# A change to a kernel

A Trainium2 kernel in raw Bass. Each change is traced through the code before it is run; then its result is given, and at the end why.

## The inputs

From the reference program:

~~~python
kernel_name = 'mk_adaln_d1_jaxref_r8_0cb672'
_drawn_inputs = setup_inputs
def setup_inputs(seed: int=0):
    np.random.seed(seed)
    _w = jnp.asarray
    def _L0_attn_setup():
        import jax, jax.numpy as jnp
        import numpy as np
        HEADS = 8
        BLOCK = 32
        key = jax.random.key(seed)
        ks = jax.random.split(key, 4)
        b, n, d, f = (4, 512, 128, 128)
        x = jax.random.normal(ks[0], (b, n, d), dtype=jnp.float32)
        w_qkv = jax.random.normal(ks[1], (3 * d, d), dtype=jnp.float32) * d ** (-0.5)
        w_out = jax.random.normal(ks[2], (d, d), dtype=jnp.float32) * d ** (-0.5)
        b_out = jnp.zeros((d,), dtype=jnp.float32)
        proj = jax.random.normal(ks[3], (HEADS, d // HEADS, f), dtype=jnp.float32) * (d // HEADS) ** (-0.5)
        return {'x': x, 'w_qkv': w_qkv, 'w_out': w_out, 'b_out': b_out, 'proj': proj}
    _L0_attn_in = _L0_attn_setup()
    def _L0_ffn_setup():
        import jax, jax.numpy as jnp
        import numpy as np
        E, D, F, GATE_DIM = (8, 128, 512, 16)
        B, T = (2, 256)
        key = jax.random.key(seed)
        ks = jax.random.split(key, 7)
        s = 0.02
        return {'hidden_states': jax.random.normal(ks[0], (B, T, D), dtype=jnp.float32), 'w_red': jax.random.normal(ks[1], (D, GATE_DIM), dtype=jnp.float32) * s, 'wg': jax.random.normal(ks[2], (E, GATE_DIM), dtype=jnp.float32), 'w1': jax.random.normal(ks[3], (E, D, F), dtype=jnp.float32) * s, 'b1': jax.random.normal(ks[4], (E, F), dtype=jnp.float32) * s, 'w2': jax.random.normal(ks[5], (E, F, D), dtype=jnp.float32) * s, 'b2': jax.random.normal(ks[6], (E, D), dtype=jnp.float32) * s}
    _L0_ffn_in = _L0_ffn_setup()
    _L0_c = _w((lambda *s: np.random.randn(*s).astype(np.float32) * 0.05)(4, 128))
    _L0_wmod = _w((lambda *s: np.random.randn(*s).astype(np.float32) * 0.05)(128, 6 * 128) * 128 ** (-0.5))
    _d = {'L0_attn_x': _L0_attn_in['x'], 'L0_attn_w_qkv': _L0_attn_in['w_qkv'], 'L0_attn_w_out': _L0_attn_in['w_out'], 'L0_attn_b_out': _L0_attn_in['b_out'], 'L0_attn_proj': _L0_attn_in['proj'], 'L0_ffn_w_red': _L0_ffn_in['w_red'], 'L0_ffn_wg': _L0_ffn_in['wg'], 'L0_ffn_w1': _L0_ffn_in['w1'], 'L0_ffn_b1': _L0_ffn_in['b1'], 'L0_ffn_w2': _L0_ffn_in['w2'], 'L0_ffn_b2': _L0_ffn_in['b2'], 'L0_c': _L0_c, 'L0_wmod': _L0_wmod}
    _x0 = _d['L0_attn_x']
    _d['L0_attn_x'] = jax.random.normal(jax.random.fold_in(jax.random.key(seed), 1), (4, 1024, 128), dtype=_x0.dtype)
    del _x0
    return _d
def setup_inputs(seed=0):
    import zlib
    import numpy as np
    out = dict(_drawn_inputs(seed))
    spreads = {'L0_attn_b_out': (0.0, 0.341)}
    factors = {'L0_attn_proj': 8.0,
     'L0_ffn_w_red': 8.0,
     'L0_ffn_wg': 8.0,
     'L0_ffn_w1': 8.0,
     'L0_ffn_b1': 8.0,
     'L0_ffn_w2': 8.0,
     'L0_ffn_b2': 23.641}
    for name, (base, spread) in spreads.items():
        noise = np.random.default_rng([zlib.crc32(name.encode()), seed]).standard_normal(out[name].shape)
        drawn = base * np.exp(spread * noise) if base else spread * noise
        out[name] = jnp.asarray(drawn.astype(out[name].dtype))
    for name, factor in factors.items():
        out[name] = (out[name] * factor).astype(out[name].dtype)
    return out
~~~

## The kernel

This version passes the check below. Parts that the changes do not touch are left out, as marked.

~~~python
from contextlib import ExitStack
import concourse.bass as bass
from concourse import mybir
P = 128
ALU = mybir.AluOpType
ACT = mybir.ActivationFunctionType
AX = mybir.AxisListType
F32 = mybir.dt.float32
F32R = mybir.dt.float32r
BF16 = mybir.dt.bfloat16
I32 = mybir.dt.int32
EPS = 1e-5
def adaln_kernel(nc, x, w_qkv, w_out, b_out, proj, w_red, wg, w1, b1_t, w2, b2, c_cols, wmod, out):
    B, N, D = x.shape
# ... lines 15 to 17 left out
    T = B * N
    NT = T // P
    TG = 4
    GT = TG * P
    NG = T // GT
    GB_ = N // GT
    BLK = 32
    NC = P // BLK
    VW = HD + 1
    HH = H // 2
    FC = F // P
# ... lines 29 to 34 stand in the diff
    BODY = HEAD + (SLOTS - 1 - HEAD) // RING * RING
    R = 3 * D + 1
    assert D == P and FEAT == P and H * HD == P and HH == NC and 2 * HD == BLK
    xf = x.rearrange("b n d -> (b n) d")
    of = out.rearrange("b n d -> (b n) d")
    sorted_rows = nc.dram_tensor("sorted_rows", [DUMMY + P, R], F32, kind="Internal").ap()
    ctx = ExitStack()
    with ctx:
        def sb(name, shape, dt=F32):
            return ctx.enter_context(nc.sbuf_tensor(name, shape, dt))
        def sem(name):
            return ctx.enter_context(nc.semaphore(name))
        x_all = sb("x_all", [P, NT, D])
# ... lines 48 to 55 left out
        wo_g = sb("wo_g", [P, B, P])
        bout_bc = sb("bout_bc", [P, D])
        wmod_sb = sb("wmod_sb", [P, 6 * D])
        cT = sb("cT", [P, B])
        ecT = sb("ecT", [P, B])
        siluT = sb("siluT", [P, B])
# ... lines 62 to 69 stand in the diff
        wg_sq = sb("wg_sq", [E, GD])
        wg_n = sb("wg_n", [E, 4])
        wg_u = sb("wg_u", [E, GD])
        wgT = sb("wgT", [GD, E])
        w_gate = sb("w_gate", [P, E])
# ... lines 75 to 78 left out
        before = sb("before", [P, P], BF16)
# ... lines 80 to 82 left out
        ids = sb("ids", [P, NT])
        pad_rec = sb("pad_rec", [P, R])
# ... lines 85 to 97 left out
        phi = sb("phi", [P, 4, 2, GT])
        a_sb = sb("a_sb", [P, 2, HH, TG, BLK])
        vbd = sb("vbd", [P, TG, H, NC, VW])
        den = sb("den", [P, TG * NC])
        rden = sb("rden", [P, TG * NC])
# ... lines 103 to 114 stand in the diff
        lge = sb("lge", [P, TG, E])
        lgs = sb("lgs", [P, TG])
        score = sb("score", [P, TG])
        cand = sb("cand", [P, TG, E])
        cmax = sb("cmax", [P, TG])
        pick = sb("pick", [P, TG, E], BF16)
        carry = sb("carry", [P, E])
# ... lines 122 to 138 stand in the diff
        endt = sb("endt", [P, 2, E])
        skip = sb("skip", [P, E])
        past = sb("past", [P, SLOTS, E])
        hop = sb("hop", [P, SLOTS, E])
        expf = sb("expf", [P, 2, SLOTS])
        rowf = sb("rowf", [P, 2, SLOTS])
        region0 = sb("region0", [P, E])
        tiles128 = sb("tiles128", [P, NT])
        slot_no = sb("slot_no", [P, SLOTS])
        exp_i = sb("exp_i", [P, SLOTS], I32)
        row_i = sb("row_i", [P, SLOTS], I32)
        carry_i = sb("carry_i", [P, E], I32)
        rin = sb("rin", [P, RING, R])
# ... lines 152 to 158 left out
        tok = sb("tok", [P, RING], I32)
# ... lines 160 to 166 left out
        l_attn = sem("l_attn"); l_mod = sem("l_mod"); l_c = sem("l_c"); l_gate = sem("l_gate"); l_x0 = sem("l_x0"); l_x = sem("l_x")
        l_exp = sem("l_exp")
        c_pool = sem("c_pool"); c_dve = sem("c_dve"); c_mix = sem("c_mix"); c_exp = sem("c_exp"); set_silu = sem("set_silu")
        p_mix = sem("p_mix"); p_cols = sem("p_cols"); p_wv = sem("p_wv"); p_rows = sem("p_rows"); p_turn = sem("p_turn"); p_gate = sem("p_gate")
        set_khi = sem("set_khi"); set_mix = sem("set_mix"); set_cols = sem("set_cols"); set_wv = sem("set_wv"); set_rows = sem("set_rows")
        set_mod = sem("set_mod"); c_mod = sem("c_mod"); set_turn = sem("set_turn"); set_gate = sem("set_gate"); set_wg = sem("set_wg")
        set_perm = sem("set_perm"); c_wg = sem("c_wg"); c_wgr = sem("c_wgr"); set_wog = sem("set_wog"); set_bout = sem("set_bout")
# ... lines 174 to 184 stand in the diff
        f_out = [sem(f"f_out{b}") for b in range(RING)]
        block = ctx.enter_context(nc.Block())
        def pad_region(eng, e):
            row = eng.value_load(carry_i[0:1, e:e + 1], min_val=e * REGION, max_val=e * REGION + T)
            eng.dma_start(sorted_rows[bass.ds(row, P), :], pad_rec[:, :]).then_inc(s_tail, 16)
        @block.sync
        def _(sp):
            sp.dma_start(wqkv_sb[:, :, :], w_qkv.rearrange("(j r) d -> r j d", j=3)).then_inc(l_attn, 16)
            sp.dma_start(proj_bd[:, 0, :], proj.rearrange("h k f -> (h k) f")).then_inc(l_attn, 16)
            xt = xf.rearrange("(t p) d -> p t d", p=P)
            sp.dma_start(x_all[:, 0:TG, :], xt[:, 0:TG, :]).then_inc(l_x0, 16)
            sp.dma_start(cT[:, :], c_cols).then_inc(l_c, 16)
            sp.dma_start(wmod_sb[:, :], wmod).then_inc(l_mod, 16)
            sp.dma_start(wo_sb[:, :], w_out).then_inc(l_gate, 16)
            sp.dma_start(bout_bc[:, :], b_out.rearrange("(a d) -> a d", a=1).partition_broadcast(P)).then_inc(l_gate, 16)
            sp.dma_start(wred_sb[:, :], w_red).then_inc(l_gate, 16)
            sp.dma_start(wg_sb[:, :], wg).then_inc(l_gate, 16)
            sp.dma_start(x_all[:, TG:NT, :], xt[:, TG:NT, :]).then_inc(l_x, 16)
            by_expert = w1b2[:, :].rearrange("p (e f) -> p e f", e=E)
            sp.dma_start(by_expert[:, :, 0:F], w1.rearrange("e d f -> d e f")).then_inc(l_exp, 16)
            sp.dma_start(w2_sb[:, :].rearrange("p (e c d) -> p e c d", e=E, c=FC),
                         w2.rearrange("e (c p) d -> p e c d", p=P)).then_inc(l_exp, 16)
            sp.dma_start(b1_cols[:, :], b1_t).then_inc(l_exp, 16)
# ... lines 208 to 230 stand in the diff
            def reload_slot(s, b):
                sp.wait_ge(f_yd, s - RING + 1)
                load_slot(s, b)
            for s, row in enumerate(first_rows):
                sp.dma_start(rin[:, s, :], sorted_rows[bass.ds(row, P), :]).then_inc(f_in[s], 16)
            with sp.Fori(RING, WHOLE - RING + 1, RING) as s:
# ... lines 237 to 241 left out
        def _(pool):
            g_ = nc.gpsimd
            g_.memset(ident[:, :], 0.0).then_inc(c_pool, 1)
            g_.memset(ones_b[:, :], 1.0).then_inc(c_pool, 1)
            g_.memset(blk_mask[:, :, :], 1.0).then_inc(c_pool, 1)
            g_.memset(neg_half[:, :], -0.5)
            g_.iota(tiles128[:, :], [[P, NT]], base=0, channel_multiplier=0, allow_small_or_imprecise_dtypes=True)
            g_.iota(region0[:, :], [[REGION, E]], base=0, channel_multiplier=0, allow_small_or_imprecise_dtypes=True)
            g_.iota(slot_no[:, :], [[1, SLOTS]], base=0, channel_multiplier=0, allow_small_or_imprecise_dtypes=True)
            g_.iota(rev[:, :], [[-1, E]], base=E, channel_multiplier=0, allow_small_or_imprecise_dtypes=True)
            g_.iota(ids[:, :], [[P, NT]], base=0, channel_multiplier=1,
                    allow_small_or_imprecise_dtypes=True).then_inc(c_pool, 1)
            pool.wait_ge(c_pool, 4)
            g_.affine_select(out=ident[:, :], in_=ident[:, :], compare_op=ALU.not_equal, fill=1.0,
                             base=0, pattern=[[-1, P]], channel_multiplier=1).then_inc(c_pool, 1)
            g_.affine_select(out=before[:, :], in_=ones_b[:, :], compare_op=ALU.is_gt, fill=0.0,
                             base=0, pattern=[[1, P]], channel_multiplier=-1).then_inc(c_pool, 1)
            g_.affine_select(out=blk_mask[:, :, :], in_=blk_mask[:, :, :], compare_op=ALU.is_ge, fill=0.0,
                             base=0, pattern=[[-BLK, NC], [0, VW]], channel_multiplier=1).then_inc(c_pool, 1)
            pool.wait_ge(c_pool, 7)
            g_.affine_select(out=blk_mask[:, :, :], in_=blk_mask[:, :, :], compare_op=ALU.is_ge, fill=0.0,
                             base=BLK - 1, pattern=[[BLK, NC], [0, VW]], channel_multiplier=-1).then_inc(c_pool, 1)
            pool.wait_ge(l_attn, 32)
            g_.affine_select(out=proj_bd[:, 1:H, :], in_=proj_bd[:, 0:1, :].broadcast_to([P, H - 1, FEAT]),
# ... lines 266 to 268 left out
            g_.affine_select(out=proj_bd[:, :, :], in_=proj_bd[:, :, :], compare_op=ALU.is_ge, fill=0.0,
                             base=HD - 1, pattern=[[HD, H], [0, FEAT]], channel_multiplier=-1).then_inc(c_pool, 1)
            def rsqrt(out, in_, done):
                n = in_.shape[0]
                g_.tensor_tensor(out, in_, neg_half[0:n, 0:in_.shape[1]], ALU.pow).then_inc(done, 1)
            def norm1_apply(g):
                pool.wait_ge(l_x, 16)
                pool.wait_ge(s_ln1, 3 * g + 3)
                rsqrt(ln1_rs[:, :], ln1_ve[:, :], s_rs1)
                g_.tensor_tensor(xc[:, :, :], x_all[:, bass.ds(g * TG, TG), :], ln1_mv[:, :, 0:1].broadcast_to([P, TG, D]),
                                 ALU.subtract).then_inc(s_xc, 1)
                pool.wait_ge(s_rs1, g + 1)
                pool.wait_ge(s_xc, g)
                pool.wait_ge(s_xt, g)
                g_.tensor_tensor(xn[:, :, :], xc[:, :, :], ln1_rs[:, :].unsqueeze(2).broadcast_to([P, TG, D]),
                                 ALU.mult).then_inc(s_xn, 1)
            pool.wait_ge(s_ln1, 3)
            rsqrt(ln1_rs[:, :], ln1_ve[:, :], s_rs1)
            def setup_rows():
                pool.wait_ge(set_mod, 1)
                pool.wait_ge(set_turn, 1)
                g_.tensor_tensor(wo_g[:, :, :], woT[:, :].unsqueeze(1).broadcast_to([P, B, P]), mod_bc[:, :, 0, :],
# ... lines 291 to 293 left out
                g_.tensor_tensor(mod_bc[:, :, 0, :], mod_bc[:, :, 0, :],
                                 bout_bc[:, :].unsqueeze(1).broadcast_to([P, B, D]), ALU.mult).then_inc(set_bout, 1)
            def wait_then(s, value):
                pool.wait_ge(s, value)
                pool.sem_inc(seq_pool, 1)
            def residual_base(g, first):
# ... lines 300 to 304 left out
                g_.tensor_tensor(xb[:, :, :], x_all[:, bass.ds(g * TG, TG), :],
                                 mod_bc[:, bass.ds(g // GB_, 1), 0, :].broadcast_to([P, TG, D]), ALU.add).then_inc(s_xb, 1)
            def split_lo(g):
                pool.wait_ge(s_hi, g + 1)
                g_.tensor_tensor(hT_lo[:, bass.ds(g % 2, 1), :].rearrange("p a n -> p (a n)"), hT[:, :],
                                 hT_hi[:, bass.ds(g % 2, 1), :].rearrange("p a n -> p (a n)").bitcast(F32), ALU.subtract).then_inc(s_lo, 1)
            def norm2_scale(g, first):
                pool.wait_ge(s_rs2, g + 1)
                pool.wait_ge(s_nh, g + 1)
                g_.tensor_tensor(h2[:, :, :], h2[:, :, :], ln2_rs[:, :].unsqueeze(2).broadcast_to([P, TG, D]), ALU.mult).then_inc(s_nm, 1)
# ... lines 315 to 360 stand in the diff
                    build_scale(g - 2, firstp2)
                if prev:
                    pool.wait_ge(s_ln2, 3 * g)
                    rsqrt(ln2_rs[:, :], ln2_ve[:, :], s_rs2)
            split_lo(0)
# ... lines 366 to 373 stand in the diff
            residual_base(NG - 1, False)
            scatter(NG - 3)
            pool.wait_ge(s_ln2, 3 * NG)
            rsqrt(ln2_rs[:, :], ln2_ve[:, :], s_rs2)
            build_scale(NG - 2, False)
            scatter(NG - 2)
            build_scale(NG - 1, False)
            scatter(NG - 1)
            def put(s, b):
                wait_then(f_yd, s + 1)
                g_.indirect_dma_start(out=of[:, :], out_offset=bass.IndirectOffsetOnAxis(ap=tok[:, b:b + 1], axis=0),
                                      in_=yo[:, b, :], in_offset=None, bounds_check=T - 1,
                                      oob_is_err=False).then_inc(f_out[b], 16)
            with pool.Fori(0, WHOLE - RING + 1, RING) as s:
# ... lines 388 to 394 left out
        def _(act):
# ... lines 396 to 400 left out
            def exp_head(g, h, between):
                act.wait_ge(s_x, 2 * (H * g + h + 1))
                if not (isinstance(g, int) and g == 0 and h < 2):
                    act.wait_ge(s_phi, 2 * (H * g + h - 1))
                nc.scalar.activation(ebuf[:, h % 2, :, :], x_ps[h % 2], ACT.Relu, scale=-1.0).then_inc(s_neg, 1)
                between()
                act.wait_ge(s_neg, H * g + h + 1)
# ... lines 408 to 414 left out
            def keep_hT(g, first):
# ... lines 416 to 418 left out
                else:
                    act.wait_ge(s_v, g)
                    act.wait_ge(s_lo, g)
                nc.scalar.activation(hT[:, :], t_ps, ACT.Identity, bias=modT[:, 0, bass.ds(g, 1)],
                                     scale=modT[:, 1, bass.ds(g, 1)]).then_inc(s_ht, 1)
            def keep_v(g, first):
# ... lines 425 to 427 left out
                nc.scalar.copy(vals[:, :, :, :].rearrange("p t h d -> p (t h d)"), t_ps).then_inc(s_vs, 1)
            def keep_h2T(g):
                act.wait_ge(s_h2t, g + 1)
                nc.scalar.copy(h2T[:, :, :].rearrange("p t d -> p (t d)"), t_ps if is_last(g) else m_ps).then_inc(s_h2ts, 1)
            def keep_logits(g):
                act.wait_ge(s_lg, g + 1)
                if not (isinstance(g, int) and g == 0):
                    act.wait_ge(s_lgd, g)
                nc.scalar.copy(lg_sb[:, :, :].rearrange("p t e -> p (t e)"), (ps[:, 6, :] if is_last(g) else m_ps)[:, 0:TG * E]).then_inc(s_lgs, 1)
# ... lines 437 to 439 left out
            def step(g, now, prev, prev2, nxt, first=False, first2=False):
                for h in range(H):
                    def older():
                        if h < 2 and prev:
                            keep_a(g - 1, h + 6, first2)
                        if h >= 2 and now:
                            keep_a(g, h - 2, first)
                    if h == 3 and prev2:
                        keep_h2T(g - 2)
                    if h == 4 and prev2:
                        keep_logits(g - 2)
                    if now:
                        exp_head(g, h, older)
                    else:
                        older()
                    if h == 0 and now:
                        keep_v(g, first)
                    if h == 5 and prev2:
                        gate_exp(g - 2)
                    if h == 5 and nxt:
                        keep_hT(g + 1, False)
# ... lines 461 to 463 left out
            step(0, True, False, False, True, first=True)
            step(1, True, True, False, True, first2=True)
            with act.Fori(2, NG - 1) as g:
                step(g, True, True, True, True)
            step(NG - 1, True, True, True, False)
# ... lines 469 to 474 left out
            act.wait_ge(s_table, 1)
# ... lines 476 to 481 left out
            def gelu(s, b):
                e = act.value_load(exp_i[0:1, bass.ds(s, 1)], min_val=0, max_val=E - 1)
                for j in range(FC // 2):
                    act.wait_ge(f_h, 2 * s + j + 1)
                    for i in range(2):
                        c_ = 2 * j + i
                        last = nc.scalar.activation(gT[:, b, c_, :], h_ps[b][:, j, i * P:(i + 1) * P], ACT.Gelu,
                                                    bias=b1_cols[:, bass.ds(e * FC + c_, 1)])
                last.then_inc(f_g, 1)
            act.wait_ge(s_table, 2)
            act.wait_ge(l_exp, 64)
            keep_in(0, 0)
            with act.Fori(0, WHOLE - RING + 1, RING) as s:
# ... lines 495 to 502 left out
        def _(pe):
            mm = nc.tensor.matmul
            def keep_busy(n, bank):
                for _ in range(n):
                    mm(bank, ones_b[:, :], ones_b[:, :].unsqueeze(1).broadcast_to([P, 4, P]), start=True, stop=True)
# ... lines 508 to 514 left out
            def turn_xn(g, first):
                pe.wait_ge(s_xn, g + 1)
                if not first:
                    pe.wait_ge(s_vs, g)
# ... lines 519 to 525 left out
            for j in range(2):
                last = mm(ps[:, 6, 8 * j:8 * j + B], wmod_sb[:, j * D:(j + 1) * D], siluT[:, :], start=True, stop=True)
# ... lines 528 to 548 left out
            def feats(g, h):
                if h == 0:
                    pe.wait_ge(s_lo, g + 1)
                if isinstance(g, int) and g == 0 and h < 2:
                    pe.wait_ge(set_mix, h + 1)
                hi, lo = (part[:, bass.ds(g % 2, 1), :].rearrange("p a n -> p (a n)") for part in (hT_hi, hT_lo))
                for j in range(2):
                    if not (isinstance(g, int) and g == 0 and h < 2):
# ... lines 557 to 560 left out
            def scores(g, h):
                pe.wait_ge(s_phi, 2 * (H * g + h + 1))
                if not (isinstance(g, int) and g == 0 and h == 0):
                    pe.wait_ge(s_asb, H * g + h)
                for t in range(TG):
                    for c_ in range(NC):
                        at = t * P + c_ * BLK
                        last = mm(a_ps[c_ * BLK:(c_ + 1) * BLK, t * BLK:(t + 1) * BLK],
                                  phi[:, h % 4, 1, at:at + BLK], phi[:, h % 4, 0, at:at + BLK], start=True, stop=True)
# ... lines 570 to 580 left out
            def project_out(g, bank=m_ps):
                pe.wait_ge(s_ot, g + 1)
                pe.wait_ge(set_wog, 1)
                for t in range(TG):
                    last = mm(bank[:, t * P:(t + 1) * P], oT[:, t, :], wo_g[:, bass.ds(g // GB_, 1), :].rearrange("p a d -> p (a d)"),
                              start=True, stop=True)
                last.then_inc(s_y, 1)
            def values(g):
                if isinstance(g, int) and g == 0:
# ... lines 590 to 594 left out
            def turn_h2(g, bank=m_ps):
                pe.wait_ge(s_h2, g + 1)
                for t in range(TG):
                    last = nc.tensor.transpose(bank[:, t * P:(t + 1) * P], h2m_of(g)[:, t, :], ident[:, :])
# ... lines 599 to 613 left out
            def step(g, prev, prev2, nxt):
                for h in range(H):
                    feats(g, h)
                    if h == 0:
                        values(g)
                    if h == 3 and prev2:
                        gate(g - 2)
                    if h == 5 and prev:
                        if prev2:
                            pe.wait_ge(s_lgs, g - 1)
                        project_out(g - 1)
                    if h == 7 and prev2:
                        pe.wait_ge(s_x2, g)
                        rank(g - 2)
                    if h < 2 and prev:
                        scores(g - 1, h + 6)
                    if h >= 2:
                        scores(g, h - 2)
                    if isinstance(g, int) and g == 0:
                        if h < B:
                            setup_rows(h)
                        if h == 5:
                            setup_turns()
                        if h == 7:
                            setup_gate()
                    if h == 0 and prev:
                        if isinstance(g, int) and g == 1:
                            pe.wait_ge(set_gate, 1)
                        apply_values(g - 1, 0, isinstance(g, int) and g == 1)
                    if h == 2 and prev2:
                        if not (isinstance(g, int) and g == 2):
                            pe.wait_ge(s_pos, g - 2)
                        pe.wait_ge(s_x2, g - 1)
                        turn_h2(g - 2)
                    if h == 2 and prev:
                        apply_values(g - 1, 1, False)
                    if h == 5 and nxt:
# ... lines 651 to 657 stand in the diff
                scores(NG - 1, H - 2 + half)
                keep_busy(5, x_ps[0][:, 0, :])
                apply_values(NG - 1, half, False)
            pe.wait_ge(s_pos, NG - 2)
            turn_h2(NG - 2)
# ... lines 663 to 665 left out
            pe.wait_ge(s_lgs, NG - 1)
# ... lines 667 to 671 left out
            pe.wait_ge(s_pos, NG - 1)
# ... lines 673 to 685 left out
            def expert_of(s):
                return pe.value_load(exp_i[0:1, bass.ds(s, 1)], min_val=0, max_val=E - 1)
            def outer(s, b, e):
                if not (isinstance(s, int) and s < 2):
                    pe.wait_ge(f_s, 2 * (s - 2) + 1)
                pe.wait_ge(f_g, s + 1)
                for c_ in range(FC):
                    last = mm(ps[:, 6 + b % 2, 0:D], gT[:, b % 2, c_, :], w2_sb[:, bass.ds(e * (FC * D) + c_ * D, D)],
# ... lines 694 to 696 left out
            pe.wait_ge(s_table, 2)
            pe.wait_ge(l_exp, 64)
            pe.wait_ge(s_pos, NG)
# ... lines 700 to 710 left out
            with pe.Fori(HEAD, BODY - RING + 1, RING) as s:
# ... lines 712 to 719 left out
        def _(dve):
            v = nc.vector
            v.memset(pad_rec[:, 0:3 * D], 0.0)
            v.memset(pad_rec[:, 3 * D:R], float(T)).then_inc(c_dve, 1)
            def norm1_stats(g, tiles, first):
# ... lines 725 to 728 left out
                for t in tiles:
                    last = v.bn_stats(ln1_st[:, t, :], x_all[:, bass.ds(g * TG + t, 1), :].rearrange("p a d -> p (a d)"))
                if TG - 1 in tiles:
                    last.then_inc(s_ln1, 1)
            def norm1_moments(g):
                dve.wait_ge(s_ln1, 3 * g + 1)
                dve.sem_inc(seq_dve, 1)
# ... lines 736 to 741 left out
            def split_hi(g, first):
# ... lines 743 to 745 left out
                v.tensor_copy(hT_hi[:, bass.ds(g % 2, 1), :].rearrange("p a n -> p (a n)"), hT[:, :]).then_inc(s_hi, 1)
# ... lines 747 to 755 left out
            dve.wait_ge(s_rs1, 1)
# ... lines 757 to 765 left out
            for i in range(2):
# ... lines 767 to 770 left out
                if i == 0:
                    dve.wait_ge(p_cols, 1)
                    v.tensor_copy(modT[:, 0, :].rearrange("p (b r) -> p b r", b=B), ps[:, 6, 0:B].unsqueeze(2).broadcast_to([P, B, GB_]))
                    v.tensor_scalar(modT[:, 1, :].rearrange("p (b r) -> p b r", b=B), ps[:, 6, 8:8 + B].unsqueeze(2).broadcast_to([P, B, GB_]),
# ... lines 775 to 782 left out
            v.tensor_copy(silu_bc[:, :, :], siluT[:, :].unsqueeze(2).broadcast_to([P, B, P])).then_inc(set_silu, 1)
            v.tensor_copy(carry[:, :], region0[:, :]).then_inc(s_cr, 1)
            v.tensor_copy(vbd[:, :, :, :, HD:VW].rearrange("p t h c o -> p (t h) (c o)"),
                          blk_mask[:, :, 0].unsqueeze(1).broadcast_to([P, TG * H, NC])).then_inc(c_dve, 1)
            def setup_rows(b):
                dve.wait_ge(p_rows, b + 1)
                v.tensor_copy(mod_bc[:, b, :, :].rearrange("p j d -> p (j d)"), m_ps).then_inc(set_rows, 1)
# ... lines 790 to 801 left out
            rows = mod_bc[:, :, 0:4:3, :]
            def setup_mod_a():
                dve.wait_ge(set_rows, B)
                v.tensor_scalar(signs[:, :, :, :], rows, 0.0, 2.0, ALU.is_ge, ALU.mult)
                for j in range(2):
                    last = v.scalar_tensor_tensor(out=mags[:, :, j, :], in0=rows[:, :, j, :], scalar=-1.0, in1=rows[:, :, j, :],
                                                  op0=ALU.mult, op1=ALU.max)
                last.then_inc(c_mod, 1)
            def setup_mod_b():
                v.tensor_scalar(mod_bc[:, :, 2, :], mod_bc[:, :, 2, :], 1.0, None, ALU.add)
                dve.wait_ge(c_mod, 1)
                v.tensor_scalar(mags[:, :, :, :], mags[:, :, :, :], 0.25, None, ALU.max).then_inc(c_mod, 1)
                dve.wait_ge(c_mod, 2)
                for j in range(2):
                    last = v.scalar_tensor_tensor(out=rows[:, :, j, :], in0=signs[:, :, j, :], scalar=-1.0, in1=mags[:, :, j, :],
# ... lines 817 to 826 left out
            def features(g, h):
                if not (isinstance(g, int) and g == 0 and h < 4):
                    dve.wait_ge(s_a, H * g + h - 3)
                for j in range(2):
                    dve.wait_ge(s_exp, 2 * (H * g + h) + j + 1)
                    v.scalar_tensor_tensor(out=phi[:, h % 4, j, :], in0=x_ps[h % 2][:, j, :], scalar=0.0,
                                           in1=ebuf[:, h % 2, j, :], op0=ALU.max, op1=ALU.add).then_inc(s_phi, 1)
            def keep_values(g, c, first):
                dve.wait_ge(s_vs, g + 1)
# ... lines 836 to 849 left out
            def normalise_out(g, half):
                dve.wait_ge(s_nrm, 2 * (2 * g + half) + 2)
                v.tensor_tensor(o_sb[:, :, half, :], o3[:, :, 0:HD], rden[:, :].unsqueeze(2).broadcast_to([P, TG * NC, HD]),
                                ALU.mult).then_inc(s_on, 1)
            def turn_o(g, first):
                dve.wait_ge(s_on, 2 * g + 2)
                if not first:
                    dve.wait_ge(s_y, g)
                v.transpose(oT[:, :, :].rearrange("p t s -> p (t s)"), o_sb[:, :, :, :].rearrange("p u s d -> p (u s d)")).then_inc(s_ot, 1)
# ... lines 859 to 866 stand in the diff
                for t in range(TG):
                    last = v.bn_stats(ln2_st[:, t, :], x2_of(g)[:, t, :])
                last.then_inc(s_ln2, 1)
            def norm2_moments(g):
                dve.wait_ge(s_ln2, 3 * g + 1)
                dve.sem_inc(seq_dve, 1)
# ... lines 873 to 877 left out
            def norm2_center(g, tiles, first):
                if not first:
                    dve.wait_ge(s_h2, g)
                for t in tiles:
                    last = v.scalar_tensor_tensor(out=h2[:, t, :], in0=x2_of(g)[:, t, :], scalar=ln2_mv[:, t, 0:1],
                                                  in1=mod_bc[:, bass.ds(g // GB_, 1), 2, :].rearrange("p a d -> p (a d)"),
                                                  op0=ALU.subtract, op1=ALU.mult)
                if TG - 1 in tiles:
                    last.then_inc(s_nh, 1)
            def norm2_scale_last():
                dve.wait_ge(s_rs2, NG)
                dve.wait_ge(s_nh, NG)
                v.tensor_tensor(h2[:, :, :], h2[:, :, :], ln2_rs[:, :].unsqueeze(2).broadcast_to([P, TG, D]), ALU.mult).then_inc(s_nm, 1)
                dve.wait_ge(s_nm, NG)
                v.tensor_tensor(h2m_of(NG - 1), h2[:, :, :], mod_bc[:, B - 1:B, 1, :].broadcast_to([P, TG, D]),
                                ALU.add).then_inc(s_h2, 1)
            def route_max(g):
                dve.wait_ge(s_lgs, g + 1)
                v.tensor_reduce(top[:, :], lg_sb[:, :, :], AX.X, ALU.max).then_inc(s_rt, 1)
            def route_below(g):
                dve.wait_ge(s_rt, 3 * g + 1)
                v.tensor_tensor(lgd[:, :, :], lg_sb[:, :, :], top[:, :].unsqueeze(2).broadcast_to([P, TG, E]), ALU.subtract).then_inc(s_lgd, 1)
            def route_first(g):
                dve.wait_ge(s_lgd, g + 1)
                v.scalar_tensor_tensor(out=cand[:, :, :], in0=lgd[:, :, :], scalar=0.0,
                                       in1=rev[:, :].unsqueeze(1).broadcast_to([P, TG, E]), op0=ALU.is_ge, op1=ALU.mult).then_inc(s_rt, 1)
# ... lines 904 to 906 left out
                v.tensor_tensor(pick[:, :, :], cand[:, :, :], cmax[:, :].unsqueeze(2).broadcast_to([P, TG, E]),
                                ALU.is_equal).then_inc(s_pick, 1)
            def score_sum(g):
                dve.wait_ge(s_ex, g + 1)
                v.tensor_reduce(lgs[:, :], lge[:, :, :], AX.X, ALU.add).then_inc(s_gs, 1)
            def score_inverse(g, first):
                dve.wait_ge(s_gs, g + 1)
                if not first:
                    dve.wait_ge(s_gbs, g)
                v.reciprocal(score[:, :], lgs[:, :]).then_inc(s_sc, 1)
            def position_rows(g):
                dve.wait_ge(s_rk, g + 1)
                dve.wait_ge(s_cr, g + 1)
                v.tensor_tensor(posf[:, :, :], m_ps[:, 0:TG * E].rearrange("p (t e) -> p t e", e=E),
                                carry[:, :].unsqueeze(1).broadcast_to([P, TG, E]), ALU.add).then_inc(s_ps, 1)
            def position_own(g):
                dve.wait_ge(s_ps, 2 * g + 1)
                v.tensor_tensor(carry[:, :], m_ps[:, TG * E:(TG + 1) * E], carry[:, :], ALU.add).then_inc(s_cr, 1)
                v.tensor_tensor(posr3[:, :, :], posf[:, :, :], pick[:, :, :], ALU.mult).then_inc(s_ps, 1)
            def position_sum(g):
                dve.wait_ge(s_ps, 2 * g + 2)
# ... lines 928 to 936 stand in the diff
                    if isinstance(g, int) and g == 0:
                        if h == 0:
                            setup_norms()
                        if h < B:
# ... lines 941 to 950 left out
                    if h == 0:
                        if prev:
                            normalise_sum(g - 1, 0)
                        if nxt:
                            norm1_stats(g + 1, range(TG // 2), False)
                        if prev:
                            normalise_inverse(g - 1, 0)
                        if nxt:
                            norm1_stats(g + 1, range(TG // 2, TG), False)
                        if prev:
                            normalise_out(g - 1, 0)
                    if h == 2:
                        if prev:
                            normalise_sum(g - 1, 1)
                        if nxt:
                            norm1_moments(g + 1)
                        if prev:
                            normalise_inverse(g - 1, 1)
                        if nxt:
                            norm1_variance(g + 1)
                        if prev:
# ... lines 972 to 976 left out
                    if h == 4:
                        if prev2:
                            route_max(g - 2)
                        keep_values(g, 2, first)
                        if prev2:
                            route_below(g - 2)
                        keep_values(g, 3, first)
                        if prev2:
                            route_first(g - 2)
                    if h == 5 and prev:
                        residual(g - 1)
                    if h == 5 and nxt:
                        split_hi(g + 1, False)
                    if h == 6:
                        if prev2:
                            score_sum(g - 2)
                        if prev:
                            norm2_stats(g - 1)
                        if prev2:
                            score_inverse(g - 2, firstp2)
                        if prev:
                            norm2_moments(g - 1)
                    if h == 7:
                        if prev2:
                            position_rows(g - 2)
                        if prev:
                            norm2_center(g - 1, range(0, 1), firstp)
                        if prev2:
                            position_own(g - 2)
                        if prev:
                            norm2_center(g - 1, range(1, 2), firstp)
                        if prev2:
                            position_sum(g - 2)
                        if prev:
                            norm2_center(g - 1, range(2, TG), firstp)
                        if prev2:
                            position_out(g - 2, firstp2)
# ... lines 1014 to 1020 stand in the diff
                normalise_sum(NG - 1, half)
                normalise_inverse(NG - 1, half)
                normalise_out(NG - 1, half)
            turn_o(NG - 1, False)
# ... lines 1025 to 1047 left out
            v.tensor_copy(carry_i[:, :], carry[:, :]).then_inc(s_table, 1)
            position_out(NG - 1, False)
            v.tensor_tensor(cnt[:, :], carry[:, :], region0[:, :], ALU.subtract).then_inc(s_tab, 1)
            dve.wait_ge(s_tab, 1)
            v.tensor_tensor(full[:, :, :], cnt[:, :].unsqueeze(2).broadcast_to([P, E, NT]),
                            tiles128[:, :].unsqueeze(1).broadcast_to([P, E, NT]), ALU.is_gt).then_inc(s_tab, 1)
            dve.wait_ge(s_tab, 2)
            v.tensor_reduce(nt[:, :], full[:, :, :], AX.X, ALU.add).then_inc(s_tab, 1)
            dve.wait_ge(s_tab, 3)
            v.tensor_scalar(skip[:, :], nt[:, :], -float(P), float(REGION), ALU.mult, ALU.add)
            v.tensor_copy(endt[:, 0, :], nt[:, :]).then_inc(s_tab, 1)
            src, n = 0, 4
            for sh in (1, 2, 4):
                dve.wait_ge(s_tab, n)
                v.tensor_copy(endt[:, 1 - src, 0:sh], endt[:, src, 0:sh])
                v.tensor_tensor(endt[:, 1 - src, sh:E], endt[:, src, sh:E], endt[:, src, 0:E - sh], ALU.add).then_inc(s_tab, 1)
                src, n = 1 - src, n + 1
            dve.wait_ge(s_tab, 7)
            v.tensor_tensor(past[:, :, :], slot_no[:, :].unsqueeze(2).broadcast_to([P, SLOTS, E]),
                            endt[:, src, :].unsqueeze(1).broadcast_to([P, SLOTS, E]), ALU.is_ge).then_inc(s_tab, 1)
            dve.wait_ge(s_tab, 8)
            v.tensor_tensor(hop[:, :, :], past[:, :, :], skip[:, :].unsqueeze(1).broadcast_to([P, SLOTS, E]), ALU.mult)
            v.tensor_reduce(expf[:, 0, :], past[:, :, :], AX.X, ALU.add).then_inc(s_tab, 1)
            dve.wait_ge(s_tab, 9)
            v.tensor_scalar(exp_i[:, :], expf[:, 0, :], float(E - 1), None, ALU.min)
            v.tensor_reduce(rowf[:, 0, :], hop[:, :, :], AX.X, ALU.add).then_inc(s_tab, 1)
            dve.wait_ge(s_tab, 10)
            v.scalar_tensor_tensor(out=rowf[:, 1, :], in0=slot_no[:, :], scalar=float(P), in1=rowf[:, 0, :],
                                   op0=ALU.mult, op1=ALU.add).then_inc(s_tab, 1)
            dve.wait_ge(s_tab, 11)
            v.tensor_scalar(row_i[:, :], rowf[:, 1, :], float(DUMMY), None, ALU.min).then_inc(s_table, 1)
            dve.wait_ge(s_table, 2)
            def expert_of(s):
                return dve.value_load(exp_i[0:1, bass.ds(s, 1)], min_val=0, max_val=E - 1)
            def take_weights(s, b):
                e = dve.value_load(exp_i[0:1, bass.ds(s, 1)], min_val=0, max_val=E - 1)
                v.tensor_copy(w_slot[b], w1b2[:, bass.ds(e * (F + D), F + D)]).then_inc(f_w, 1)
            def finish(s, b, k):
                dve.wait_ge(f_w, s + 1)
                dve.wait_ge(f_y, s + 1)
                v.tensor_tensor(y1[:, b % 2, :], ps[:, 6 + b % 2, 0:D], w_slot[b][:, F:F + D], ALU.add).then_inc(f_s, 1)
                if not (isinstance(s, int) and s < RING):
                    dve.wait_ge(f_out[b], 16 * k)
                v.tensor_copy(tok[:, b:b + 1], rin[:, b, 3 * D:R])
                dve.wait_ge(f_s, 2 * s + 1)
                v.tensor_tensor(y2[:, b % 2, :], y1[:, b % 2, :], rin[:, b, 2 * D:3 * D], ALU.mult).then_inc(f_s, 1)
                dve.wait_ge(f_s, 2 * s + 2)
# ... lines 1095 to 1103 left out
            with dve.Fori(HEAD + 1, BODY - RING + 2, RING) as s:
# ... lines 1105 to 1131 left out
~~~

## The check

Each version is built for the chip and then run in the instruction-level simulator with its race detector on. The run must end, and the outputs must be finite and agree with the reference within bounds. A version can fail by a data race, a semaphore race, a deadlock, NaN or inf, wrong values, a read of memory that it has not written, or a refusal by the build. The simulator fills memory that was never written with NaN and refuses most reads of bytes that still belong to an earlier tile.

## Change 1, to the kernel above

~~~diff
--- before.py
+++ after.py
@@ -29,6 +29,7 @@
     REGION = T + P
     DUMMY = E * REGION
     SLOTS = NT + E - 1
+    RECS = 3
     RING = 6
     WHOLE = SLOTS // RING * RING
     HEAD = RING - 1
@@ -62,8 +63,6 @@
         silu_bc = sb("silu_bc", [P, B, P])
         modT = sb("modT", [P, 2, NG])
         mod_bc = sb("mod_bc", [P, B, 4, D])
-        signs = sb("signs", [P, B, 2, D])
-        mags = sb("mags", [P, B, 2, D])
         wred_sb = sb("wred_sb", [P, GD])
         wredT = sb("wredT", [GD, P])
         wg_sb = sb("wg_sb", [E, GD])
@@ -103,12 +102,10 @@
         o_sb = sb("o_sb", [P, TG * NC, 2, HD])
         oT = sb("oT", [P, TG, P])
         xb = sb("xb", [P, TG, D])
-        x2 = sb("x2", [P, TG, D])
         ln2_st = sb("ln2_st", [P, TG, 6])
         ln2_mv = sb("ln2_mv", [P, TG, 2])
         ln2_rs = sb("ln2_rs", [P, TG])
         h2 = sb("h2", [P, TG, D])
-        h2m = sb("h2m", [P, TG, D])
         h2T = sb("h2T", [P, TG, P])
         top = sb("top", [P, TG])
         lgd = sb("lgd", [P, TG, E])
@@ -122,17 +119,23 @@
         posf = sb("posf", [P, TG, E])
         posr3 = sb("posr3", [P, TG, E])
         posr = sb("posr", [P, TG])
-        pos = sb("pos", [P, TG], I32)
+        pos = sb("pos", [P, RECS, TG], I32)
         lg_sb = sb("lg_sb", [P, TG, E])
-        rec = sb("rec", [P, TG, R])
-        rec_last = phi[:, :, :, :].rearrange("p a b n -> p (a b n)")[:, 0:TG * R].rearrange("p (t r) -> p t r", t=TG)
-        pos_last = sb("pos_last", [P, TG], I32)
+        rec = sb("rec", [P, RECS, TG * R])
+        signs = rec[:, 2, 0:2 * B * D].rearrange("p (b j d) -> p b j d", b=B, j=2)
+        mags = rec[:, 1, 0:2 * B * D].rearrange("p (b j d) -> p b j d", b=B, j=2)
+        def rec_of(g):
+            if isinstance(g, int):
+                return rec[:, g % RECS, :].rearrange("p (t r) -> p t r", t=TG)
+            return rec[:, bass.ds(g % RECS, 1), :].rearrange("p a (t r) -> p (a t) r", t=TG)
+        def pos_of(g):
+            return pos[:, bass.ds(g % RECS, 1), :].rearrange("p a t -> p (a t)")
         def is_last(g):
             return isinstance(g, int) and g == NG - 1
         def x2_of(g):
-            return rec_last[:, :, D:2 * D] if is_last(g) else x2[:, :, :]
+            return rec_of(g)[:, :, D:2 * D]
         def h2m_of(g):
-            return rec_last[:, :, 0:D] if is_last(g) else h2m[:, :, :]
+            return rec_of(g)[:, :, 0:D]
         cnt = sb("cnt", [P, E])
         full = sb("full", [P, E, NT])
         nt = sb("nt", [P, E])
@@ -174,11 +177,11 @@
         s_x = sem("s_x"); s_a = sem("s_a"); s_av = sem("s_av"); s_y = sem("s_y"); s_xt = sem("s_xt")
         s_v = sem("s_v"); s_h2t = sem("s_h2t"); s_lg = sem("s_lg"); s_rk = sem("s_rk")
         s_exp = sem("s_exp"); s_asb = sem("s_asb"); s_ht = sem("s_ht"); s_h2ts = sem("s_h2ts"); s_ex = sem("s_ex")
-        s_neg = sem("s_neg"); s_xb = sem("s_xb"); s_rec = sem("s_rec"); s_gbs = sem("s_gbs"); s_scat = sem("s_scat")
+        s_neg = sem("s_neg"); s_xb = sem("s_xb"); s_gbs = sem("s_gbs"); s_scat = [sem(f"s_scat{i}") for i in range(RECS)]
         s_phi = sem("s_phi"); s_ln1 = sem("s_ln1"); s_xn = sem("s_xn"); s_vbd = sem("s_vbd"); s_nrm = sem("s_nrm")
         s_on = sem("s_on"); s_ot = sem("s_ot"); s_x2 = sem("s_x2"); s_ln2 = sem("s_ln2"); s_h2 = sem("s_h2")
         s_rt = sem("s_rt"); s_pick = sem("s_pick"); s_sc = sem("s_sc"); s_lgd = sem("s_lgd"); s_ps = sem("s_ps"); s_pos = sem("s_pos")
-        s_hi = sem("s_hi"); s_lo = sem("s_lo"); s_vs = sem("s_vs"); s_nh = sem("s_nh"); s_lgs = sem("s_lgs"); s_ids = sem("s_ids"); s_xc = sem("s_xc"); s_nm = sem("s_nm"); s_gs = sem("s_gs"); s_pr = sem("s_pr"); f_s = sem("f_s"); seq_pool = sem("seq_pool"); seq_dve = sem("seq_dve"); seq_sp = sem("seq_sp"); s_rs1 = sem("s_rs1"); s_rs2 = sem("s_rs2"); s_tab = sem("s_tab"); s_cr = sem("s_cr"); s_table = sem("s_table"); s_tail = sem("s_tail")
+        s_hi = sem("s_hi"); s_lo = sem("s_lo"); s_vs = sem("s_vs"); s_nh = sem("s_nh"); s_lgs = sem("s_lgs"); s_ids = sem("s_ids"); s_xc = sem("s_xc"); s_nm = sem("s_nm"); s_gs = sem("s_gs"); s_pr = sem("s_pr"); f_s = sem("f_s"); seq_pool = sem("seq_pool"); seq_dve = sem("seq_dve"); s_rs1 = sem("s_rs1"); s_rs2 = sem("s_rs2"); s_tab = sem("s_tab"); s_cr = sem("s_cr"); s_table = sem("s_table"); s_tail = sem("s_tail")
         f_in = [sem(f"f_in{b}") for b in range(RING)]
         f_t = sem("f_t"); f_table = sem("f_table"); f_ts = sem("f_ts"); f_w = sem("f_w"); f_h = sem("f_h"); f_g = sem("f_g")
         f_y = sem("f_y"); f_yd = sem("f_yd");
@@ -208,23 +211,14 @@
             sp.dma_start(by_expert[:, :, F:F + D], b2.rearrange("(a e) f -> a e f", a=1).partition_broadcast(P)).then_inc(l_exp, 16)
             sp.wait_ge(c_dve, 1)
             sp.dma_start(sorted_rows[DUMMY:DUMMY + P, :], pad_rec[:, :]).then_inc(s_tail, 16)
-            def copy_record(g, first):
-                sp.wait_ge(s_h2, g + 1)
-                sp.sem_inc(seq_sp, 1)
-                if not first:
-                    sp.wait_ge(s_scat, 16 * TG * g)
-                sp.dma_start(rec[:, :, 0:D], h2m[:, :, :]).then_inc(s_rec, 16)
-                sp.dma_start(rec[:, :, D:2 * D], x2[:, :, :]).then_inc(s_rec, 16)
-            copy_record(0, True)
-            with sp.Fori(1, NG - 1) as g:
-                copy_record(g, False)
             sp.wait_ge(s_table, 1)
             for e in range(E // 2):
                 pad_region(sp, e)
             sp.wait_ge(s_table, 2)
             first_rows = [sp.value_load(row_i[0:1, s:s + 1], min_val=0, max_val=DUMMY) for s in range(RING)]
             sp.wait_ge(s_tail, 16 * (E + 1))
-            sp.wait_ge(s_scat, 16 * NT)
+            for i in range(RECS):
+                sp.wait_ge(s_scat[i], 16 * TG * ((NG - i + RECS - 1) // RECS))
             def load_slot(s, b):
                 row = sp.value_load(row_i[0:1, bass.ds(s, 1)], min_val=0, max_val=DUMMY)
                 sp.dma_start(rin[:, b, :], sorted_rows[bass.ds(row, P), :]).then_inc(f_in[b], 16)
@@ -315,46 +309,44 @@
                 pool.wait_ge(s_nm, g + 1)
                 if not first:
                     pool.wait_ge(s_h2t, g)
-                    pool.wait_ge(s_rec, 32 * g)
-                g_.tensor_tensor(h2m[:, :, :], h2[:, :, :], mod_bc[:, bass.ds(g // GB_, 1), 1, :].broadcast_to([P, TG, D]),
+                g_.tensor_tensor(h2m_of(g), h2[:, :, :], mod_bc[:, bass.ds(g // GB_, 1), 1, :].broadcast_to([P, TG, D]),
                                  ALU.add).then_inc(s_h2, 1)
             def build_scale(g, first):
                 pool.wait_ge(s_sc, g + 1)
-                if not first and not is_last(g):
-                    wait_then(s_scat, 16 * TG * g)
-                if is_last(g):
-                    pool.wait_ge(s_h2, NG)
-                to = rec_last if is_last(g) else rec
+                to = rec_of(g)
                 g_.tensor_copy(to[:, :, 3 * D:3 * D + 1], ids[:, bass.ds(g * TG, TG)].unsqueeze(2)).then_inc(s_ids, 1)
                 g_.tensor_tensor(to[:, :, 2 * D:3 * D], mod_bc[:, bass.ds(g // GB_, 1), 3, :].broadcast_to([P, TG, D]),
                                  score[:, :].unsqueeze(2).broadcast_to([P, TG, D]), ALU.mult).then_inc(s_gbs, 1)
-            def scatter(g):
-                pool.wait_ge(s_pos, g + 1)
-                pool.wait_ge(s_gbs, g + 1)
-                pool.wait_ge(s_ids, g + 1)
-                if is_last(g):
-                    pool.wait_ge(s_h2, NG)
-                else:
-                    wait_then(s_rec, 32 * (g + 1))
-                rows, rows_at = (rec_last, pos_last) if is_last(g) else (rec, pos)
-                for t in range(TG):
+            def scatter(g, tiles=range(TG)):
+                if 0 in tiles:
+                    pool.wait_ge(s_pos, g + 1)
+                    pool.wait_ge(s_gbs, g + 1)
+                    pool.wait_ge(s_ids, g + 1)
+                    pool.wait_ge(s_h2, g + 1)
+                for t in tiles:
                     g_.indirect_dma_start(out=sorted_rows[:, :],
-                                          out_offset=bass.IndirectOffsetOnAxis(ap=rows_at[:, t:t + 1], axis=0),
-                                          in_=rows[:, t, :], in_offset=None).then_inc(s_scat, 16)
+                                          out_offset=bass.IndirectOffsetOnAxis(ap=pos[:, g % RECS, t:t + 1], axis=0),
+                                          in_=rec[:, g % RECS, t * R:(t + 1) * R], in_offset=None).then_inc(s_scat[g % RECS], 16)
             def step(g, nxt=False, prev=False, prev2=False, prev3=False, firstp=False, firstp2=False):
                 if prev2:
                     norm2_scale(g - 2, firstp2)
                 if prev3:
-                    scatter(g - 3)
+                    scatter(g - 3, [0])
                 if prev:
                     residual_base(g - 1, firstp)
+                if prev3:
+                    scatter(g - 3, [1])
                 if nxt:
                     norm1_apply(g + 1)
+                if prev3:
+                    scatter(g - 3, [2])
                 if isinstance(g, int) and g == 0:
                     pool.wait_ge(c_wg, 3)
                     rsqrt(wg_n[:, 2:3], wg_n[:, 1:2], c_wgr)
                 if nxt:
                     split_lo(g + 1)
+                if prev3:
+                    scatter(g - 3, [3])
                 if isinstance(g, int) and g == 0:
                     setup_rows()
                 if prev2:
@@ -366,8 +358,7 @@
             step(0, nxt=True)
             step(1, nxt=True, prev=True, firstp=True)
             step(2, nxt=True, prev=True, prev2=True, firstp2=True)
-            step(3, nxt=True, prev=True, prev2=True, prev3=True)
-            with pool.Fori(4, NG - 1) as g:
+            for g in range(3, NG - 1):
                 step(g, nxt=True, prev=True, prev2=True, prev3=True)
             step(NG - 1, prev=True, prev2=True, prev3=True)
             norm2_scale(NG - 2, False)
@@ -651,7 +642,7 @@
                         turn_xn(g + 1, False)
             step(0, False, False, True)
             step(1, True, False, True)
-            with pe.Fori(2, NG - 1) as g:
+            for g in range(2, NG - 1):
                 step(g, True, True, True)
             step(NG - 1, True, True, False)
             for half in range(2):
@@ -859,8 +850,8 @@
             def residual(g):
                 dve.wait_ge(s_y, g + 1)
                 dve.wait_ge(s_xb, g + 1)
-                if not (isinstance(g, int) and g == 0) and not is_last(g):
-                    dve.wait_ge(s_rec, 32 * g)
+                if g >= RECS:
+                    dve.wait_ge(s_scat[g % RECS], 16 * TG * (g // RECS))
                 v.tensor_tensor(x2_of(g), (t_ps if is_last(g) else m_ps).rearrange("p (t d) -> p t d", t=TG), xb[:, :, :], ALU.add).then_inc(s_x2, 1)
             def norm2_stats(g):
                 dve.wait_ge(s_x2, g + 1)
@@ -928,9 +919,7 @@
                 v.tensor_reduce(posr[:, :], posr3[:, :, :], AX.X, ALU.add).then_inc(s_pr, 1)
             def position_out(g, first):
                 dve.wait_ge(s_pr, g + 1)
-                if not first and not is_last(g):
-                    dve.wait_ge(s_scat, 16 * TG * g)
-                v.tensor_copy((pos_last if is_last(g) else pos)[:, :], posr[:, :]).then_inc(s_pos, 1)
+                v.tensor_copy(pos_of(g), posr[:, :]).then_inc(s_pos, 1)
             def step(g, prev, prev2, nxt, first=False, firstp=False, firstp2=False):
                 for h in range(H):
                     features(g, h)
@@ -1014,7 +1003,7 @@
             step(0, False, False, True, first=True)
             step(1, True, False, True, firstp=True)
             step(2, True, True, True, firstp2=True)
-            with dve.Fori(3, NG - 1) as g:
+            for g in range(3, NG - 1):
                 step(g, True, True, True)
             step(NG - 1, True, True, False)
             for half in range(2):
~~~

### Trace

1. Hunks in order, with NG=8, TG=4, D=128, R=385, NT=32.
 - `RECS = 3` is added.
 - `signs`, `mags`, `x2`, `h2m`, `pos_last` and `rec_last` (a view of `phi`) go. `rec` becomes [P,3,1540] and `pos` [P,3,4]. `signs` is now slot 2 columns 0:1024, and `mags` slot 1 columns 0:1024.
 - `x2_of`, `h2m_of` and `pos_of` pick slot `g % RECS`.
 - `s_rec` and `seq_sp` go; `s_scat` becomes three semaphores.
 - SP loses `copy_record` and waits on all three at the end.
 - Pool: `norm2_scale`, `build_scale`, `scatter` and `step` change, and the loop is unrolled.
 - PE and DVE loops are unrolled; `residual` gets a new wait; `position_out` loses its wait.

2. Space. Bytes per partition removed: 4096+4096+2048+2048+6160+16+16 = 18480. Bytes added: 18480 (`rec`) + 48 (`pos`) = 18528. Growth is 48 bytes; the full total cannot be formed from the printed lines. Semaphores: two out, two more in, so the count is level.

3. Shapes. `rec[:, s, :].rearrange("p (t r) -> p t r", t=TG)` gives [P,4,385]. `signs` takes 2*4*128 = 1024 of 1540 columns and becomes [P,4,2,128], as its users index it. The scatter source `rec[:, g % RECS, t * R:(t + 1) * R]` is [P,385], equal to a `sorted_rows` row. Its offset `pos[:, g % RECS, t:t + 1]` is [P,1] I32. All operands stay fp32 in SBUF, with dim 0 stepping one row, so each engine may take them.

4. Does any caller pass a register to code that now needs an int? `if g >= RECS`, `pos_of` and `scatter` run on DVE and Pool, whose steps are now Python ints. `h2m_of` is also called by PE, now unrolled as well. ACT keeps `act.Fori(2, NG - 1)`, but its printed functions touch neither `rec` nor `pos`. On PE, g=2 as an int skips `pe.wait_ge(s_pos, g - 2)`, which had value 0 and held nothing back.

5. Aliased scratch. `setup_mod_a` and `setup_mod_b` write and read `signs` and `mags` on DVE, and the printed setup calls stand under `g == 0`; part of that block is left out. Slot 1 is first overwritten by `residual(1)`, in DVE step 2 at h=5; slot 2 by `residual(2)` in step 3. These come later on DVE, and `residual` first waits for `s_xb`, which Pool raises after its own wait for `set_mod`, the increment on the last of the setup's reads. Pool's first writes there follow `s_nh` 2 and 3, raised by DVE later still. Slot 0, taken first by `residual(0)` in step 1, is not aliased.

6. Slot reuse by `residual`. g=0,1,2 do not wait. g=3 waits `s_scat[0]` ≥ 64, which is four scatters of group 0. g=5 waits `s_scat[2]` ≥ 64. g=6 waits `s_scat[0]` ≥ 128 (groups 0 and 3). g=7 waits `s_scat[1]` ≥ 128 (groups 1 and 4). Each value equals everything issued on that semaphore so far, so only the full increments meet it. Could group 3's increments fill the wait at 64? `scatter(3)` waits `s_pos` ≥ 4, from `position_out(3)`, behind `residual(3)` on DVE; it cannot be in flight then. The Trainium skill's DMA page warns that two DMAs sharing a semaphore make partial values ambiguous; only totals are awaited here.

7. Other writers of a slot lost their own waits. `norm2_scale(g)` waits `s_nh` ≥ g+1, which follows `residual(g)` and its scatter wait; PE's read of the old h2m is covered by `pool.wait_ge(s_h2t, g)`. `build_scale(g)` waits `s_sc` ≥ g+1, raised on DVE after `residual(g)`. `position_out(g)` waits `s_pr` ≥ g+1 and is likewise behind `residual(g)`; the offsets in `pos` that group g-3's DMAs read are finished with by then.

8. Last group, slot 1: `norm2_scale_last` on DVE overwrites h2m(4). PE read that in `turn_h2(4)`, before `rank(4)`; rank leads through `s_rk` to `position_out(4)`, then `scatter(4)`, whose completion `residual(7)` awaited. The read is ordered before the write.

9. Does a scatter see a whole record? It waits `s_pos`, `s_gbs`, `s_ids` and now `s_h2` ≥ g+1. Those cover offsets, scale columns, ids and h2m. x2 has no direct wait, but `norm2_stats` waits `s_x2`, `norm2_moments` follows through `s_ln2`, and `s_h2` follows that chain. Tiles 1 to 3 come later on the same queue, so tile 0's waits cover them. The `s_rec` completion was for copies that no longer exist.

10. Can the split scatters deadlock? DVE `residual(3)` in step 4 needs all of Pool step 3's scatters. Tile 3 stands after `split_lo(4)`, which needs `s_hi` ≥ 5, from `split_hi(4)` in DVE step 3, h=5. The scatter itself needs `position_out(0)`, DVE step 2. Middle trip: `residual(5)` in DVE step 6 needs Pool step 5, which needs DVE step 5 at most. Last: `residual(7)` after DVE step 7 needs `scatter(4)`, in Pool step 7, which needs `position_out(4)` from DVE step 6. At g=7 `nxt` is false but the four `prev3` calls remain. The tail's `scatter(5)` to `scatter(7)` use slots 2, 0, 1, whose later residuals do not exist, so nothing waits in a circle.

11. SP end. Counts are i=0: (8+2)//3=3; i=1: 9//3=3; i=2: 8//3=2, that is 192, 192 and 128. Groups 0,3,6 / 1,4,7 / 2,5 issue exactly these. Reads of `sorted_rows` still follow all scatters and `s_tail`. SP now reaches `pad_region` without the old copies, but `s_table` ≥ 1 still guards `carry_i`, and the pads start at each region's end row.

12. `score` reuse stays under `s_gbs`; `ids` is constant; `phi` is no longer borrowed. No printed line uses the removed names.

13. Weighing: the riskiest access is `residual(g)` rewriting a slot that scatters three groups older read; `dve.wait_ge(s_scat[g % RECS], 16 * TG * (g // RECS))` closes it, and the other writers stand behind it. What remains open is the 48-byte growth and hidden lines. The forecast is a pass.

Verdict before the run: it passes the check (chance of passing: 87 in 100).

### Result

The version passed the check. It also gave the right result on a Trainium2 chip.

## Why change 1 passed

A near version failed with a semaphore race:

~~~text
SemaphoreRace: DVE (I-5586) waits for semaphore $150 s_scat >= 64, which can be met by Pool (I-496) (incremented it to 16), Pool (I-504) (incremented it to 32), Pool (I-515) (incremented it to 48), Pool (I-520) (incremented it to 64) and also by Pool (I-520) (incremented it to 64), Pool (I-538) (incremented it to 80), Pool (I-546) (incremented it to 96), Pool (I-557) (incremented it to 112): on hardware the wait may pass after either.
~~~

From that version to this one (the hunks that bear on the fault; one other is left out):

~~~diff
--- before.py
+++ after.py
@@ -178,5 +178,5 @@
         s_v = sem("s_v"); s_h2t = sem("s_h2t"); s_lg = sem("s_lg"); s_rk = sem("s_rk")
         s_exp = sem("s_exp"); s_asb = sem("s_asb"); s_ht = sem("s_ht"); s_h2ts = sem("s_h2ts"); s_ex = sem("s_ex")
-        s_neg = sem("s_neg"); s_xb = sem("s_xb"); s_gbs = sem("s_gbs"); s_scat = sem("s_scat")
+        s_neg = sem("s_neg"); s_xb = sem("s_xb"); s_gbs = sem("s_gbs"); s_scat = [sem(f"s_scat{i}") for i in range(RECS)]
         s_phi = sem("s_phi"); s_ln1 = sem("s_ln1"); s_xn = sem("s_xn"); s_vbd = sem("s_vbd"); s_nrm = sem("s_nrm")
         s_on = sem("s_on"); s_ot = sem("s_ot"); s_x2 = sem("s_x2"); s_ln2 = sem("s_ln2"); s_h2 = sem("s_h2")
@@ -326,5 +327,5 @@
                     g_.indirect_dma_start(out=sorted_rows[:, :],
                                           out_offset=bass.IndirectOffsetOnAxis(ap=pos[:, g % RECS, t:t + 1], axis=0),
-                                          in_=rec[:, g % RECS, t * R:(t + 1) * R], in_offset=None).then_inc(s_scat, 16)
+                                          in_=rec[:, g % RECS, t * R:(t + 1) * R], in_offset=None).then_inc(s_scat[g % RECS], 16)
             def step(g, nxt=False, prev=False, prev2=False, prev3=False, firstp=False, firstp2=False):
                 if prev2:
@@ -850,7 +851,6 @@
                 dve.wait_ge(s_y, g + 1)
                 dve.wait_ge(s_xb, g + 1)
-                if not (isinstance(g, int) and g < RECS):
-                    dve.wait_ge(s_scat, 16 * TG * (g - RECS + 1))
-                    dve.sem_inc(seq_dve, 1)
+                if g >= RECS:
+                    dve.wait_ge(s_scat[g % RECS], 16 * TG * (g // RECS))
                 v.tensor_tensor(x2_of(g), (t_ps if is_last(g) else m_ps).rearrange("p (t d) -> p t d", t=TG), xb[:, :, :], ALU.add).then_inc(s_x2, 1)
             def norm2_stats(g):
@@ -1004,5 +1004,5 @@
             step(1, True, False, True, firstp=True)
             step(2, True, True, True, firstp2=True)
-            with dve.Fori(3, NG - 1) as g:
+            for g in range(3, NG - 1):
                 step(g, True, True, True)
             step(NG - 1, True, True, False)
~~~

The easiest break is reuse of a record slot: `residual(g)` overwrites what the scatters of group g-3 may still be reading. In the near version every scatter incremented one `s_scat`, and `residual(3)` waited for 16 * 4 * (3 - 3 + 1) = 64. The message shows two ways to reach 64: four Pool increments ending with I-520, or I-520 with I-538, I-546 and I-557, which by the count are likely group 0's last scatter and three of group 1's. So the wait may pass with a group 0 scatter unfinished.

The passing lines split the count: `.then_inc(s_scat[g % RECS], 16)` and `dve.wait_ge(s_scat[g % RECS], 16 * TG * (g // RECS))`. Only groups 0, 3 and 6 use `s_scat[0]`, and `scatter(3)`, the next of them after group 0, waits for `s_pos`, raised on DVE after `residual(3)`. Each wait therefore equals everything issued so far on its semaphore.

The deciding rule, in the message and the Trainium skill's DMA page, is that DMAs in flight sharing a semaphore make a partial count ambiguous. The kernel before the change kept one `s_scat` but waited `16 * TG * g`, all that had been issued. The version passed on the chip too; no chip result is given for the near version.

The trace in hindsight. Step 6 decided it: it checked the `s_scat` values it listed against all that had been issued (it left out g=4, which waits `s_scat[1]` for 64, group 1's total), and asked whether group 3 could fill the wait at 64. Its values recount right: 64 at g=3 and g=5, 128 at g=6 and g=7; SP's 192, 192 and 128 and the 48 bytes of growth also hold. A slip: step 3 says "All operands stay fp32 in SBUF", but `pos` is I32, as that step itself states just before; nothing hangs on it. Step 5 leaned on setup calls partly left out, and step 10 on the hidden waits of `residual_base` and the hidden place of `residual(7)`. The pass settles the unformed space total and those hidden lines for this build.

To carry over. When buffer reuse moves from waiting for all DMAs to waiting for those a few groups back, check that no later group's DMA can increment the same semaphore before that wait passes, unless that increment is ordered after those the wait counts; one semaphore per slot, awaited at its full issued total, meets this here.
